# A change to a kernel

A Trainium2 kernel in raw Bass. Each change is traced through the code before it is run; then its result is given, and at the end why.

## The inputs

The reference program's inputs, by name, type and shape:

~~~text
x: float32 [1250, 512]
src: int32 [41250]
dst: int32 [41250]
edge_attr_8: float32 [41250, 8]
L0_gnn_ln_g: float32 [512]
L0_gnn_ln_b: float32 [512]
L0_gnn_Wq: float32 [512, 512]
L0_gnn_bq: float32 [512]
L0_gnn_Wk: float32 [512, 512]
L0_gnn_bk: float32 [512]
L0_gnn_Wv: float32 [512, 512]
L0_gnn_bv: float32 [512]
L0_gnn_W1: float32 [512, 512]
L0_gnn_b1: float32 [512]
L0_gnn_W2: float32 [512, 512]
L0_gnn_b2: float32 [512]
L0_mix_Wq: float32 [512, 512]
L0_mix_bq: float32 [512]
L0_mix_Wk: float32 [512, 512]
L0_mix_bk: float32 [512]
L0_mix_Wv: float32 [512, 512]
L0_mix_bv: float32 [512]
L0_mix_Wp: float32 [512, 512]
L0_mix_bp: float32 [512]
~~~

## The kernel

This version passes the check below. Parts that the changes do not touch are left out, as marked.

~~~python
import concourse.bass as bass
from concourse import mybir
from contextlib import ExitStack
F32 = mybir.dt.float32
BF16 = mybir.dt.bfloat16
I32 = mybir.dt.int32
U32 = mybir.dt.uint32
ALU = mybir.AluOpType
ACT = mybir.ActivationFunctionType
AX = mybir.AxisListType
N, D, H = 1250, 512, 8
HD = D // H
E = 41250
P = 128
NT = 10
NP = NT * P
LAST = N - (NT - 1) * P
KC = D // P
PIECES = ((0, 4), (4, 4), (8, 2))
HV = HD + 1
SCALE = HD ** -0.5
# ... lines 22 to 32 left out
CELLS = NP * COLS
# ... lines 34 to 50 left out
def cols_of(j):
    return PIECES[j][1] * P
# ... lines 53 to 55 left out
def emptied(k):
    return 16 * sum(PARTS[k % 4:k + 1:4])
class Count:
    def __init__(self, eng, sem):
        self.eng, self.sem, self.n = eng, sem, 0
    def inc(self, instruction):
        instruction.then_inc(self.sem, 1)
        self.n += 1
    def link(self, instruction):
        self.inc(instruction)
        self.eng.wait_ge(self.sem, self.n)
TAU = []
for _j, (_t0, _n) in enumerate(PIECES):
    TAU += [("x", _j, k) for k in range(KC)]
    TAU += [("k", _t0 + i) for i in range(_n)]
TAU_OF = {what: i for i, what in enumerate(TAU)}
PROJ = []
for _j, (_t0, _n) in enumerate(PIECES):
    PROJ += [("q", _j, m) for m in range(KC)] + [("k", _j, m) for m in range(KC)] + [("v", _t0 + i) for i in range(_n)]
for _j, (_t0, _n) in enumerate(PIECES):
# ... lines 76 to 86 stand in the diff
    ctx = ExitStack()
    with ctx:
        ctx.enter_context(nc.allow_non_contiguous_dma(reason="columns of biases; rows of edges"))
        def sb(name, shape, dt=F32):
            return ctx.enter_context(nc.sbuf_tensor(name, shape, dt))
        def sem(name):
            return ctx.enter_context(nc.semaphore(name))
        def dram(name, shape):
            return nc.dram_tensor(name, shape, F32).ap()
        w_tab = dram("w_tab", [CELLS, H])
        kv_rows = dram("kv_rows", [N, 2 * D])
        q_rows = dram("q_rows", [NP, D])
        state = dram("state", [NP, SW])
        XRES = sb("XRES", [P, NT, D])
        KT = sb("KT", [P, KC, N])
        QT = sb("QT", [P, KC, NP])
        V = sb("V", [P, NT, D])
        QMN = sb("QMN", [P, KC * NP])
        pay = sb("pay", [QL, RING, CJ, H])
        idx = sb("idx", [QL, NCH, CJ], U32)
        oc = sb("oc", [QL, NCH, CJ])
        dc = sb("dc", [QL, NCH, CJ])
        AR = sb("AR", [P, 21568])
        ident = sb("ident", [P, P])
# ... lines 111 to 118 left out
        cols = sb("cols", [P, 6, KC])
# ... lines 120 to 138 left out
        MX = [sb(f"MX{g}", [P, NT, H]) for g in range(3)]
        DG = [sb(f"DG{g}", [P, NT, H]) for g in range(3)]
        den = sb("den", [P, NT, H])
        nmx = sb("nmx", [P, 4, 2])
        fo = sb("fo", [P, 2, H])
        df = sb("df", [P, 2, H])
        rd = sb("rd", [P, 2, H])
        hot = sb("hot", [P, 48])
        down16 = sb("down16", [P, 48])
        dig = sb("dig", [P, 16])
        di = sb("di", [P, 8], I32)
        lmv = sb("lmv", [P, 2])
        lstat = sb("lstat", [P, 6])
        lr = sb("lr", [P, 2])
        idle = sb("idle", [1, 2])
        def ar(a, n, parts=P):
            return AR[0:parts, a:a + n]
        slot = [ar(2048 * i, 2048).rearrange("p (k n) -> p k n", k=KC) for i in range(4)]
        xnT = ar(8192, 5120).rearrange("p (k n) -> p k n", k=KC)
        x2T = [ar(13312 + 2048 * i, 2048).rearrange("p (k n) -> p k n", k=KC) for i in range(2)]
# ... lines 159 to 177 stand in the diff
        QM = QMN[:, :].rearrange("p (k n) -> p k n", k=KC)
        num = QMN[:, :].rearrange("p (t d) -> p t d", t=NT)
        key = QMN[0:QL, 0:NCH * WIN].rearrange("p (k w) -> p k w", w=WIN)
        r2B = QMN[:, 1760:3040]
        same = QMN[0:QL, 3040:3520].bitcast(BF16).rearrange("p (j h) -> p j h", j=CJ)
        loser = QMN[0:QL, 3520:3850].rearrange("p (k j) -> p k j", k=NCH)
        e1 = QMN[0:QL, 4000:4330]
        e2 = QMN[0:QL, 4330:4660]
        zeq = QMN[0:QL, 4330:4660].rearrange("p (k j) -> p k j", k=NCH)
        cell = QMN[0:QL, 4660:4990].rearrange("p (k j) -> p k j", k=NCH)
        oneslot = QMN[0:QL, 0:SLOTS * X].rearrange("p (s x) -> p s x", s=SLOTS)
        oc1 = QMN[0:QL, 4000:4160].rearrange("p (c s) -> p c s", c=NT)
        cum = QMN[0:QL, 4160:4320].rearrange("p (c s) -> p c s", c=NT)
        slm = QMN[0:QL, 4320:4480].rearrange("p (c s) -> p c s", c=NT)
        dmx = QMN[0:QL, 4480:4640].rearrange("p (c s) -> p c s", c=NT)
        tot = QMN[0:QL, 3040:3050]
        adj = QMN[0:QL, 3056:3066]
        sW = V[0:QL, 0:4, :].rearrange("p t d -> p (t d)")[:, 0:NCH * WIN].bitcast(I32).rearrange("p (k w) -> p k w", w=WIN)
        dW = V[0:QL, 4:8, :].rearrange("p t d -> p (t d)")[:, 0:NCH * WIN].bitcast(I32).rearrange("p (k w) -> p k w", w=WIN)
        dwin = KT[0:QL, 0:2, :].rearrange("p k n -> p (k n)")[:, 0:NCH * WIN].rearrange("p (k w) -> p k w", w=WIN)
# ... lines 198 to 227 left out
        bank = [ctx.enter_context(nc.psum_tensor(f"bank{i}", [P, 512], F32)) for i in range(8)]
# ... lines 229 to 237 left out
        s_mk_l, s_mv_l, s_mp_l, s_w1_l, s_w2_l, s_b2_l = (sem(n) for n in (
# ... lines 239 to 256 left out
        s_d, s_a, s_p = sem("dve_chain"), sem("act_chain"), sem("pool_chain")
# ... lines 258 to 262 left out
        s_r2p = sem("gain2_spread")
        s_r2b = sem("gain2_row_ready")
        s_xn = sem("normed")
        s_res = sem("residual_ready")
        s_tt = sem("transposed")
        s_ta = sem("transposes_taken")
        s_td = sem("inputs2_ready")
        s_pr = sem("projected")
        s_pf = [sem(f"projection_taken{i}") for i in range(4)]
        s_bp = sem("biases_folded")
        s_be = sem("biases_ready")
        s_krow = sem("k_rows_staged")
        s_kvst = [sem(f"kv_rows_stored{i}") for i in range(2)]
        s_vst = sem("v_rows_stored")
        s_mqn = sem("mix_q_min")
        s_mqe = sem("mix_q_parts")
        s_qm = sem("mix_q_ready")
        s_mkn = sem("mix_k_min")
        s_mke = sem("mix_k_exp")
# ... lines 282 to 287 stand in the diff
        s_ttr = sem("weighted_ready")
        s_nm = sem("shift_ready")
        s_exp = sem("exp_ready")
        s_t = sem("probs_transposed")
        s_ea = sem("even_probs_ready")
        s_ed = sem("odd_probs_ready")
        s_pv = sem("values_summed")
        s_vfa = sem("first_values_kept")
        s_vfd = sem("values_merged")
        s_df = sem("shift_change_ready")
        s_fo = sem("shift_factor_ready")
        s_r = sem("inverse_ready")
        s_fp = sem("factor_spread")
        s_fd = sem("factor_taken")
        s_rp = sem("inverse_spread")
        s_tb = sem("valuesT_ready")
        s_y = sem("y_ready")
        s_yd = sem("y_taken")
        s_var = sem("var_ready")
# ... lines 307 to 328 left out
        wv = lambda a: a.rearrange("(k p) n -> p k n", p=P)
# ... lines 330 to 337 left out
        def taken(eng, what):
            r = PROJ_OF[what]
            eng.wait_ge(s_pf[r % 4], r // 4 + 1)
        @block.sync
        def _(sp):
            tabz = w_tab.rearrange("(p r c) h -> p r (c h)", p=P, r=NT)
            wq = w_edge.rearrange("(k q j) h -> k q j h", k=NCH, q=QL)
            def load_edges():
                for a, to in ((src, sW), (dst, dW)):
                    sp.dma_start(to[:, 1:NCH, :], view(a, CE - HALO, ((CJ, QL), (CE, NCH - 1), (1, WIN)))).then_inc(s_edges, 16)
                    sp.dma_start(to[5:QL, 0, :], view(a, 5 * CJ - HALO, ((CJ, QL - 5), (1, WIN)))).then_inc(s_edges, 16)
                sp.wait_ge(s_pad, 1)
                for a, to in ((src, sW), (dst, dW)):
                    for q in range(5):
                        sp.dma_start(to[q:q + 1, 0, HALO - CJ * q:WIN], view(a, 0, ((1, 1), (1, CJ * (q + 1))))).then_inc(s_edges, 16)
            def empty(k):
                if k == 0:
                    sp.wait_ge(s_zt, 1)
                if k >= 4:
                    sp.wait_ge(s_empty[k % 4], emptied(k - 4))
# ... lines 358 to 360 left out
                for i in range(parts):
                    b, m = a * H + n // parts * i, n // parts
                    sp.dma_start(tabz[:, :, b:b + m], ztile[:, 0:m].unsqueeze(1).to_broadcast([P, NT, m])).then_inc(s_empty[k % 4], 16)
            def load_weights_of_edges(k):
                if k >= RING:
                    scattered(sp, k - RING + 1)
                sp.dma_start(pay[:, k % RING, :, :], wq[k]).then_inc(s_pay[k % 4], 16)
# ... lines 368 to 370 left out
            sp.dma_start(sWq, wv(Wq)).then_inc(s_w4[0], 16)
            load_weights_of_edges(1)
            empty(1)
            sp.dma_start(wchk, w_edge.rearrange("(p t) h -> p t h", p=QL)).then_inc(s_chk, 16)
            sp.dma_start(sWk, wv(Wk)).then_inc(s_w4[1], 16)
            load_weights_of_edges(2)
            load_weights_of_edges(3)
            empty(2)
            sp.dma_start(sWv, wv(Wv)).then_inc(s_w4[2], 16)
            empty(3)
            sp.dma_start(sMq, wv(mWq)).then_inc(s_w4[3], 16)
            for k in range(4, NCH):
                sp.wait_ge(s_pay[k % 4], 16 * (k // 4))
                load_weights_of_edges(k)
                empty(k)
            tabw = w_tab.rearrange("(t p c) h -> t p (c h)", p=P, c=COLS)
            def load_tile(w):
                g, c = w // NT, w % NT
                d0, n = GROUPS[g]
                if c == 0:
                    scattered(sp, READY[g])
                    if g == 2:
                        sp.wait_ge(s_xs, 16 * SLOTS)
                if w == 0:
                    sp.wait_ge(s_kv, NT)
                    sp.wait_ge(s_qm, 3 * KC)
                if w == 1:
                    sp.wait_ge(s_pr, len(PROJ))
                if w >= 2:
                    sp.wait_ge(s_ttr, 8 * (w - 1))
                sp.dma_start(Wt[w % 2][:, 0:n, :].rearrange("p d h -> p (d h)"), tabw[c, :, d0 * H:(d0 + n) * H]).then_inc(s_wl[w % 2], 16)
            def store(c):
                sp.wait_ge(s_fin, c + 1)
                r = rows_of(c)
                sp.dma_start(out[c * P:c * P + r, :], yo[c % 2][0:r, :]).then_inc(s_out[c % 2], 16)
            sp.wait_ge(s_flag, 1)
            with sp.If(sp.value_load(flag[0:1, 0:1], min_val=0, max_val=P) > 0):
                scattered(sp, NCH - 1)
                sp.wait_ge(s_xs, 16 * SLOTS)
            for w in range(NW):
                load_tile(w)
                if w >= 23:
                    store(w - 23)
            for c in range(7, NT):
                store(c)
            for i in range(2):
                sp.wait_ge(s_out[i], 16 * NT // 2)
        @block.gpsimd
        def _(pool):
            pool.memset(ztile[:, :], EMPTY).then_inc(s_zt, 1)
            pool.memset(ident[:, :], 0.0).then_inc(s_const, 1)
# ... lines 422 to 426 left out
            pool.affine_select(out=ident[:, :], in_=ident[:, :], compare_op=ALU.not_equal, fill=1.0,
# ... lines 428 to 459 left out
            def general():
                pool.wait_ge(s_g0, 1)
                pool.dma_start(state.rearrange("(t p) c -> p t c", p=P), g_init.unsqueeze(1).to_broadcast([P, NT, SW])).then_inc(s_gw, 16)
# ... lines 463 to 476 left out
                with pool.Fori(0, GT) as i:
# ... lines 478 to 489 left out
                    pool.indirect_dma_start(out=state, out_offset=bass.IndirectOffsetOnAxis(ap=g_wi, axis=0),
                                            in_=g_new, in_offset=None,
                                            bounds_check=NP - 1, oob_is_err=False).then_inc(s_gw, 16)
# ... lines 493 to 502 left out
            for i in range(2):
                pool.wait_ge(s_kvst[i], 16 * NT // 2)
            pool.wait_ge(s_vst, 16 * NT)
            pool.wait_ge(s_pr, len(PROJ))
# ... lines 507 to 516 left out
        def _(act):
            ch = Count(act, s_a)
            act.wait_ge(s_xpad, 1)
            for j, (t0, n) in enumerate(PIECES):
# ... lines 521 to 524 left out
                if j == 0:
                    for i, a in enumerate((ln_g, ln_b, bq, bk, mbq, b1)):
                        act.dma_start(cols[:, i, :], colv(a)).then_inc(s_col, 16)
            for i, a in enumerate((bv, mbk, mbv)):
                act.dma_start(bias_row[i][:, :], a.partition_broadcast(P)).then_inc(s_row, 16)
            def roots(j):
                t0, n = PIECES[j]
# ... lines 532 to 535 left out
            def residual(j):
                t0, n = PIECES[j]
# ... lines 538 to 540 left out
            def gain_row(j):
                t0, n = PIECES[j]
                act.wait_ge(s_r2p, j + 1)
                act.activation(r2B[:, t0 * P:(t0 + n) * P], bank[6][:, 0:n * P], ACT.Copy).then_inc(s_r2b, 1)
            def take_x(j):
                t0, n = PIECES[j]
                for k in range(KC):
                    tau = TAU_OF["x", j, k]
                    act.wait_ge(s_tt, tau + 1)
                    act.activation(xnT[:, k, t0 * P:(t0 + n) * P], bank[tau % 2][:, 0:n * P], ACT.Copy).then_inc(s_ta, 1)
            def take_q(j):
                t0, n = PIECES[j]
                for m in range(KC):
                    r = PROJ_OF["q", j, m]
                    act.wait_ge(s_pr, r + 1)
                    if j == 0 and m == 0:
                        act.wait_ge(s_be, 1)
                    act.activation(QT[:, m, t0 * P:(t0 + n) * P], bank[2 + r % 4][:, 0:n * P], ACT.Identity,
                                   bias=qbias[:, m:m + 1], scale=SCALE).then_inc(s_pf[r % 4], 1)
            def k_rows(t):
# ... lines 561 to 563 left out
                if t >= 2:
                    act.wait_ge(s_kvst[t % 2], 16 * (t // 2))
                act.activation(stg[t % 2][0:r, :], bank[tau % 2][0:r, :], ACT.Copy).then_inc(s_ta, 1)
                act.wait_ge(s_ta, tau + 1)
                act.dma_start(kv_rows[t * P:t * P + r, 0:D], stg[t % 2][0:r, :]).then_inc(s_kvst[t % 2], 16)
                taken(act, ("v", t))
# ... lines 570 to 576 left out
            for j in range(3):
# ... lines 578 to 584 left out
                t0, n = PIECES[j]
                for t in range(t0, t0 + n):
                    k_rows(t)
            act.wait_ge(s_pr, PROJ_OF["mq", 0, 0])
            act.dma_start(sMk, wv(mWk)).then_inc(s_mk_l, 16)
            act.dma_start(sMv, wv(mWv)).then_inc(s_mv_l, 16)
            act.dma_start(sMp, wv(mWp)).then_inc(s_mp_l, 16)
            act.mul(mqneg[:, :], cols[:, 4, :], -1.0).then_inc(s_a, 1)
            act.wait_ge(s_a, 1)
            def mix_q(j):
                t0, n = PIECES[j]
                for m in range(KC):
                    r = PROJ_OF["mq", j, m]
                    i = j * KC + m
                    act.wait_ge(s_pr, r + 1)
                    if i >= 2:
                        act.wait_ge(s_qm, i - 1)
                    act.activation(eQ[i % 2][:, 0:n * P], bank[2 + r % 4][:, 0:n * P], ACT.Relu, bias=mqneg[:, m:m + 1], scale=-1.0).then_inc(s_mqn, 1)
                    act.activation(rQ[i % 2][:, 0:n * P], bank[2 + r % 4][:, 0:n * P], ACT.Relu, bias=cols[:, 4, m:m + 1]).then_inc(s_pf[r % 4], 1)
                    act.wait_ge(s_mqn, i + 1)
                    act.activation(eQ[i % 2][:, 0:n * P], eQ[i % 2][:, 0:n * P], ACT.Exp, scale=-1.0).then_inc(s_mqe, 1)
# ... lines 606 to 618 stand in the diff
            for m in range(KC):
# ... lines 620 to 629 stand in the diff
                    act.activation(g_ex, g_df, ACT.Exp).then_inc(s_ga, 1)
                for c in range(NT):
                    act.wait_ge(s_gp, NT + 3 * GT + 2 * c + 1)
                    act.activation(g_q, bank[0][:, :], ACT.Copy).then_inc(s_ga, 1)
            act.wait_ge(s_flag, 1)
            with act.If(act.value_load(flag[0:1, 0:1], min_val=0, max_val=P) > 0):
                general()
            def exps(u):
                w, p = u // 4, u % 4
                g, c = w // NT, w % NT
                n = GROUPS[g][1]
                act.wait_ge(s_nm, u + 1)
                for hh in range(2):
                    act.activation(ws[u % 2][hh][:, 0:n], ws[u % 2][hh][:, 0:n], ACT.Exp, bias=nmx[:, u % 4, hh:hh + 1],
                                   accum_out=DG[g][:, c, 2 * p + hh:2 * p + hh + 1]).then_inc(s_exp, 1)
            def even_probs(u):
                g = u // 4 // NT
                nb = len(blocks(g))
                act.wait_ge(s_t, 2 * u + 1)
                if u >= 2:
                    act.wait_ge(s_pv, u - 1)
                act.activation(PT[u % 2][0][:, 0:nb * P], bank[2][:, 0:nb * P], ACT.Copy).then_inc(s_ea, 1)
            def keep(w):
                act.wait_ge(s_pv, 4 * w + 4)
                act.activation(num[:, w, :], bank[4 + w % 2][:, :], ACT.Copy).then_inc(s_vfa, 1)
# ... lines 655 to 657 left out
            def loser_k(c):
                act.wait_ge(s_kxp, c + 1)
                act.activation(KTx[c % 2][:, :, :].rearrange("p k n -> p (k n)"), bank[7][:, 0:KC * X], ACT.Copy).then_inc(s_kxe, 1)
# ... lines 661 to 678 left out
        def _(pe):
            mm = nc.tensor.matmul
            def spread(j):
                t0, n = PIECES[j]
# ... lines 683 to 685 left out
                for i in range(n):
                    last = mm(bank[6][:, i * P:(i + 1) * P], r2[:, t0 + i:t0 + i + 1].to_broadcast([P, P]), ident[:, :], start=True, stop=True)
# ... lines 688 to 691 left out
            def transpose_x(j):
                t0, n = PIECES[j]
                pe.wait_ge(s_xn, t0 + n)
                for k in range(KC):
                    tau = TAU_OF["x", j, k]
                    take(tau)
                    for i in range(n):
                        last = nc.tensor.transpose(bank[tau % 2][:, i * P:(i + 1) * P], ta[:, i, k * P:(k + 1) * P], ident[:, :])
                    last.then_inc(s_tt, 1)
            def proj(what):
                r = PROJ_OF[what]
                if r >= 4:
                    pe.wait_ge(s_pf[r % 4], r // 4)
                return bank[2 + r % 4]
            def fold(i):
# ... lines 707 to 712 left out
                if i < 2:
                    for m in range(KC):
                        for k in range(KC):
                            last = mm(bank[7][:, 4 * i + m:4 * i + m + 1], w[:, k, m * P:(m + 1) * P], cols[:, 1, k:k + 1], start=(k == 0), stop=(k == KC - 1))
                else:
                    for k in range(KC):
                        last = mm(bank[7][:, :], cols[:, 1, k:k + 1].to_broadcast([P, P]), w[:, k, :], start=(k == 0), stop=(k == KC - 1))
                last.then_inc(s_bp, 1)
            def qk(what, j, w, src_t):
                n = PIECES[j][1] * P
                for m in range(KC):
                    b = proj((what, j, m))
                    for k in range(KC):
                        last = mm(b[:, 0:n], w[:, k, m * P:(m + 1) * P], src_t(k), start=(k == 0), stop=(k == KC - 1))
                    last.then_inc(s_pr, 1)
            def row_proj(what, t, w, src_t):
                b = proj((what, t))
                for k in range(KC):
                    last = mm(b[:, :], src_t(k), w[:, k, :], start=(k == 0), stop=(k == KC - 1))
                last.then_inc(s_pr, 1)
            def k_rows(t):
# ... lines 734 to 736 left out
                for k in range(KC):
                    last = nc.tensor.transpose(bank[tau % 2][0:r, k * P:(k + 1) * P], KT[:, k, t * P:t * P + r], ident[:, :])
                last.then_inc(s_tt, 1)
            pe.wait_ge(s_const, 14)
            for j, (t0, n) in enumerate(PIECES):
# ... lines 742 to 752 left out
                for i in range(n):
                    row_proj("v", t0 + i, sWv, lambda k: x2T[j % 2][:, k, i * P:(i + 1) * P])
                for m in range(KC):
                    taken(pe, ("k", j, m))
                for i in range(n):
                    k_rows(t0 + i)
            def losers():
                pe.wait_ge(s_tot, 1)
                mm(bank[7][0:QL, 0:NT], tri[:, :], tot, start=True, stop=True)
                mm(bank[7][:, 16:16 + NT], ones[:, :], tot, start=True, stop=True).then_inc(s_base, 1)
                pe.wait_ge(s_hot, 1)
                for s in range(SLOTS):
                    last = mm(bank[7][0:X, 32:32 + NT], oneslot[:, s, :], dmx[:, :, s], start=(s == 0), stop=(s == SLOTS - 1))
# ... lines 766 to 768 left out
                mm(bank[7][0:1, 64:65], viol[:, 0:1], ones[:, 0:1], start=True, stop=True).then_inc(s_flagp, 1)
            losers()
            pe.wait_ge(s_w4[3], 16)
            def kv_sum(t):
                r = rows_of(t)
                taken(pe, ("mv", t))
                pe.wait_ge(s_km, t + 1)
                if t == 0:
                    pe.wait_ge(s_flag, 1)
                    pe.wait_ge(s_r2b, 3)
                for k in range(KC):
                    last = mm(bank[6 + k // 2][:, (k % 2) * 2 * HV:(k % 2 + 1) * 2 * HV], KM[t % 2][0:r, k * P:(k + 1) * P],
                              VM[t % 2][0:r, 2 * k:2 * k + 2, :], start=(t == 0 and k % 2 == 0), stop=(t == NT - 1 and k % 2 == 1))
                last.then_inc(s_kv, 1)
            for j, (t0, n) in enumerate(PIECES):
                if j == 0:
                    pe.wait_ge(s_ta, len(TAU))
                qk("mq", j, sMq, lambda k: xnT[:, k, t0 * P:(t0 + n) * P])
                if j == 0:
                    pe.wait_ge(s_mk_l, 16)
                    pe.wait_ge(s_mv_l, 16)
                for t in range(t0, t0 + n):
                    row_proj("mk", t, sMk, lambda k: xnT[:, k, t * P:(t + 1) * P])
                    row_proj("mv", t, sMv, lambda k: xnT[:, k, t * P:(t + 1) * P])
# ... lines 793 to 805 stand in the diff
                    if m == 0:
# ... lines 807 to 828 stand in the diff
                for c in range(NT):
                    if c:
                        pe.wait_ge(s_g0, c + 1)
                    for k in range(KC):
                        last = nc.tensor.transpose(bank[0][:, k * P:(k + 1) * P], QT[:, k, c * P:(c + 1) * P], ident[:, :])
                    last.then_inc(s_gp, 1)
                pe.wait_ge(s_g0, NT + 1)
                with pe.Fori(0, GT) as i:
                    pe.wait_ge(s_g1, i + 1)
                    mm(bank[0][0:QL, 0:QL], g_of.to_broadcast([QL, QL]), ident[0:QL, 0:QL], start=True, stop=True).then_inc(s_gp, 1)
                    pe.wait_ge(s_g2, i + 1)
                    for h in range(H):
                        last = mm(bank[1 + h // 4][0:QL, (h % 4) * QL:(h % 4 + 1) * QL], g_ws[:, h:h + 1].to_broadcast([QL, QL]), ident[0:QL, 0:QL], start=True, stop=True)
                    last.then_inc(s_gp, 1)
                    pe.wait_ge(s_g4, i + 1)
                    mm(bank[3][0:QL, :], g_eq, g_r[:, H:H + D], start=True, stop=True)
                    mm(bank[4][0:QL, 0:H], g_eq, g_r[:, 0:H], start=True, stop=True).then_inc(s_gp, 1)
                for c in range(NT):
                    pe.wait_ge(s_g6, c + 1)
                    if c:
                        pe.wait_ge(s_ga, GT + c)
                    for k in range(KC):
                        last = nc.tensor.transpose(bank[0][:, k * P:(k + 1) * P], g_prod[:, k * P:(k + 1) * P], ident[:, :])
# ... lines 852 to 855 left out
                    for k in range(KC):
                        last = mm(bank[1][:, :], g_q[:, k * P:(k + 1) * P], W12[:, k, :], start=(k == 0), stop=(k == KC - 1))
# ... lines 858 to 862 left out
            def scores(u):
# ... lines 864 to 875 left out
                for hh in range(2):
                    mm(bs[hh][:, 0:m], qs[hh], KT[64 * hh:64 * hh + 64, p, d0:d0 + m], start=True, stop=False)
                if g == 2:
                    for hh in range(2):
                        mm(bs[hh][:, m:n], qs[hh], KTx[c % 2][64 * hh:64 * hh + 64, p, :], start=False, stop=False)
                for hh in range(2):
                    mm(bs[hh][:, 0:n], identb[:, :], pen[w % 2][:, 0:n], start=False, stop=True).then_inc(s_s, 1)
            def transposes(u):
                g = u // 4 // NT
                for hh in range(2):
# ... lines 886 to 888 left out
                    for i, (a, rws, _) in enumerate(blocks(g)):
                        last = nc.tensor.transpose(bank[2 + hh][0:rws, i * P:(i + 1) * P], ws[u % 2][hh][:, a:a + rws], ident[:, :])
                    last.then_inc(s_t, 1)
            def values(u):
# ... lines 893 to 902 left out
                for i, (a, rws, t) in enumerate(bl):
                    for hh in range(2):
                        h = 2 * p + hh
                        v = V[0:rws, t, h * HD:(h + 1) * HD] if t is not None else KVx[c % 3][0:rws, D + h * HD:D + (h + 1) * HD]
                        last = mm(bank[4 + w % 2][64 * hh:64 * hh + 64, p * P:(p + 1) * P], v, PT[u % 2][hh][0:rws, i * P:(i + 1) * P],
                                  start=(i == 0), stop=(i == len(bl) - 1))
                last.then_inc(s_pv, 1)
            def spread_heads(f, done):
                for p in range(KC):
                    for hh in range(2):
                        last = mm(bank[7][64 * hh:64 * hh + 64, p * P:(p + 1) * P], f[:, 2 * p + hh:2 * p + hh + 1].to_broadcast([P, HD]), ident[:, :],
# ... lines 914 to 928 left out
            def ffn(c):
                pe.wait_ge(s_tb, c + 1)
                for k in range(KC):
                    last = mm(bank[7][:, :], tb[:, k * P:(k + 1) * P], W12[:, k, :], start=(k == 0), stop=(k == KC - 1))
                last.then_inc(s_y, 1)
            def loser_k(c):
# ... lines 935 to 938 left out
                for k in range(KC):
                    last = nc.tensor.transpose(bank[7][:, k * X:(k + 1) * X], KVx[c % 3][0:X, k * P:(k + 1) * P], ident[0:X, 0:X])
# ... lines 941 to 958 left out
        def _(dve):
# ... lines 960 to 972 left out
            def detect(k):
                span = view(key, key.offset + k * WIN + 1, (key.ap[0], (1, CJ), (1, HALO - 1)))
                ch.link(v.tensor_tensor(same, span, key[:, k, HALO:WIN].unsqueeze(2).to_broadcast([QL, CJ, HALO - 1]), ALU.is_equal))
# ... lines 976 to 978 left out
            def checks():
# ... lines 980 to 984 left out
                ch.link(v.tensor_tensor(dtmp, dc[:, :, :], limits[0:QL, :].unsqueeze(2).to_broadcast([QL, NCH, CJ]), ALU.is_ge))
# ... lines 986 to 992 left out
            def moments(j):
                t0, n = PIECES[j]
# ... lines 995 to 1002 left out
                ch.link(v.reciprocal(r1[:, a:b], sq[:, 0, a:b]))
# ... lines 1004 to 1007 left out
            def normed(j):
                t0, n = PIECES[j]
# ... lines 1010 to 1015 left out
                v.reciprocal(r2[:, t0:t0 + n], sq[:, 1, t0:t0 + n]).then_inc(s_r2, 1)
            def take_x(j):
                t0, n = PIECES[j]
                if j == 0:
                    dve.wait_ge(s_col, 96)
                if j == 2:
                    dve.wait_ge(s_pr, PROJ_OF["v", 3] + 1)
                dve.wait_ge(s_r2b, j + 1)
                for k in range(KC):
                    tau = TAU_OF["x", j, k]
                    dve.wait_ge(s_ta, tau + 1)
                    v.scalar_tensor_tensor(out=x2T[j % 2][:, k, 0:n * P], in0=xnT[:, k, t0 * P:(t0 + n) * P], scalar=cols[:, 0, k:k + 1],
                                           in1=r2B[:, t0 * P:(t0 + n) * P], op0=ALU.mult, op1=ALU.mult).then_inc(s_td, 1)
            def fold(i):
                dve.wait_ge(s_bp, i + 1)
                if i == 0:
                    ch.link(v.tensor_tensor(qbias[:, :], bank[7][:, 0:KC], cols[:, 2, :], ALU.add))
                    v.tensor_scalar(qbias[:, :], qbias[:, :], SCALE, None, ALU.mult).then_inc(s_be, 1)
                elif i == 1:
                    v.tensor_tensor(kbias[:, :], bank[7][:, KC:2 * KC], cols[:, 3, :], ALU.add).then_inc(s_be, 1)
# ... lines 1036 to 1039 left out
            def take_k(j, m):
                t0, n = PIECES[j]
                a, b = t0 * P, min((t0 + n) * P, N)
                r = PROJ_OF["k", j, m]
                dve.wait_ge(s_pr, r + 1)
                v.tensor_scalar(KT[:, m, a:b], bank[2 + r % 4][:, 0:b - a], kbias[:, m:m + 1], None, ALU.add).then_inc(s_pf[r % 4], 1)
            def take_v(t):
                r = PROJ_OF["v", t]
                dve.wait_ge(s_pr, r + 1)
                v.tensor_tensor(V[:, t, :], bank[2 + r % 4][:, :], bias_row[0][:, :], ALU.add).then_inc(s_pf[r % 4], 1)
            detect(0)
            dve.wait_ge(s_const, 14)
            v.tensor_copy(identb[:, :], ident[:, :])
# ... lines 1053 to 1092 left out
            for i, c in enumerate((dc, oc)):
# ... lines 1094 to 1113 left out
            ch.link(v.tensor_tensor(oc1, tc_.unsqueeze(1).to_broadcast([QL, NT, SLOTS]), iota[0:QL, 0:NT].unsqueeze(2).to_broadcast([QL, NT, SLOTS]), ALU.is_equal))
            ch.link(v.tensor_tensor(oc1, oc1, ok.unsqueeze(1).to_broadcast([QL, NT, SLOTS]), ALU.mult))
            ch.link(v.tensor_tensor_scan(flat(cum), flat(oc1), ones[:, 0:1].to_broadcast([QL, NT * SLOTS]), 0.0, ALU.add, ALU.mult))
# ... lines 1117 to 1119 left out
            ch.link(v.tensor_tensor(dmx, oc1, dl.unsqueeze(1).to_broadcast([QL, NT, SLOTS]), ALU.mult))
# ... lines 1121 to 1124 left out
            ch.link(v.tensor_tensor(slm, cum, adj.unsqueeze(2).to_broadcast([QL, NT, SLOTS]), ALU.add))
# ... lines 1126 to 1131 left out
            v.tensor_tensor(oneslot, sl.unsqueeze(2).to_broadcast([QL, SLOTS, X]), iota[0:QL, 0:X].unsqueeze(1).to_broadcast([QL, SLOTS, X]), ALU.is_equal).then_inc(s_hot, 1)
# ... lines 1133 to 1137 left out
            def mix_q(j):
                t0, n = PIECES[j]
                for m in range(KC):
                    i = j * KC + m
                    dve.wait_ge(s_mqe, i + 1)
                    taken(dve, ("mq", j, m))
                    v.tensor_tensor(QM[:, m, t0 * P:(t0 + n) * P], eQ[i % 2][:, 0:n * P], rQ[i % 2][:, 0:n * P], ALU.add).then_inc(s_qm, 1)
            def mix_k(t):
                r = PROJ_OF["mk", t]
                dve.wait_ge(s_pr, r + 1)
                v.tensor_tensor(zK, bank[2 + r % 4][:, :], bias_row[1][:, :], ALU.add).then_inc(s_pf[r % 4], 1)
                taken(dve, ("mk", t))
                v.tensor_scalar(eK, zK, 0.0, None, ALU.min).then_inc(s_mkn, 1)
                r = PROJ_OF["mv", t]
                dve.wait_ge(s_pr, r + 1)
                if t >= 2:
                    dve.wait_ge(s_kv, t - 1)
                v.tensor_tensor(VM[t % 2][:, :, 0:HD], bank[2 + r % 4][:, :].rearrange("p (h c) -> p h c", h=H),
                                bias_row[2][:, :].rearrange("p (h c) -> p h c", h=H), ALU.add).then_inc(s_pf[r % 4], 1)
                dve.wait_ge(s_mke, t + 1)
                v.scalar_tensor_tensor(out=KM[t % 2], in0=zK, scalar=0.0, in1=eK, op0=ALU.max, op1=ALU.add).then_inc(s_km, 1)
                dve.wait_ge(s_km, t + 1)
            dve.wait_ge(s_pr, PROJ_OF["v", NT - 1] + 1)
            for i in range(2):
                ch.link(v.memset(VM[i][:, :, HD:HV], 1.0))
            for j, (t0, n) in enumerate(PIECES):
                mix_q(j)
                for t in range(t0, t0 + n):
# ... lines 1166 to 1179 stand in the diff
            v.tensor_tensor(bias_row[0][:, :], bank[2 + r % 4][:, :], bias_row[0][:, :], ALU.add).then_inc(s_pf[r % 4], 1)
            taken(dve, ("ball",))
            ch.link(v.tensor_tensor(bias_row[0][:, :], bias_row[0][:, :], bias_row[1][:, :], ALU.add))
            dve.wait_ge(s_res, NT)
            for t in range(NT):
# ... lines 1185 to 1202 stand in the diff
                over = lambda a: a.unsqueeze(2).to_broadcast([QL, H, HD])
                ch2 = Count(dve, s_g0)
                v.memset(g_init[:, 0:H], FLOOR)
                ch2.inc(v.memset(g_init[:, H:SW], 0.0))
                for c in range(NT):
                    dve.wait_ge(s_gp, c + 1)
                    if c:
                        dve.wait_ge(s_gq, 16 * c)
                    ch2.inc(v.tensor_copy(g_q, bank[0][:, :]))
                dve.wait_ge(s_gl, 48)
                per = 14
                with dve.Fori(0, GT) as i:
                    gc.n = i * per
                    dve.wait_ge(s_gw, i * 16 + 16)
                    v.tensor_copy(g_of, g_src[:, bass.ds(i, 1)])
                    v.tensor_copy(g_o, g_src[:, bass.ds(i, 1)])
                    v.tensor_copy(g_d, g_dst[:, bass.ds(i, 1)]).then_inc(s_g1, 1)
                    dve.wait_ge(s_gp, i * 3 + (NT + 1))
                    gc.link(v.tensor_scalar(g_eq, bank[0][0:QL, 0:QL], g_of, None, ALU.is_equal))
                    v.tensor_scalar(g_pen, g_eq, -1.0, BIG, ALU.add, ALU.mult)
# ... lines 1223 to 1231 left out
                    for b in range(2):
                        gc.link(v.tensor_tensor(g_b[:, 4 * b:4 * b + 4, :], bank[1 + b][0:QL, 0:4 * QL].rearrange("p (h e) -> p h e", h=4),
                                                g_pen.unsqueeze(1).to_broadcast([QL, 4, QL]), ALU.add))
# ... lines 1235 to 1248 left out
                for c in range(NT):
                    dve.wait_ge(s_gf, 16 * c + 16)
                    gc.link(v.tensor_scalar(g_rec, g_st[:, H:2 * H], 1e-16, None, ALU.add))
                    gc.link(v.reciprocal(g_rec, g_rec))
                    if c:
                        dve.wait_ge(s_gp, NT + 3 * GT + 2 * c)
                    v.tensor_tensor(heads(g_prod), heads(g_st[:, 2 * H:SW]), g_rec.unsqueeze(2).to_broadcast([P, H, HD]), ALU.mult).then_inc(s_g6, 1)
                    dve.wait_ge(s_gp, NT + 3 * GT + 2 * c + 2)
                    v.tensor_tensor(XRES[:, c, :], bank[1][:, :], XRES[:, c, :], ALU.add).then_inc(s_g7, 1)
                for k in range(KC):
                    last = v.memset(W12[:, k, :], 0.0)
# ... lines 1260 to 1272 left out
            def weighted(u):
# ... lines 1274 to 1285 left out
                v.tensor_scalar(nmx[:, u % 4, :], MX[g][:, c, 2 * p:2 * p + 2], -1.0, None, ALU.mult).then_inc(s_nm, 1)
# ... lines 1287 to 1297 left out
            def merge(w):
# ... lines 1299 to 1301 left out
                before = den if g == 2 else DG[0]
                ch.link(v.tensor_tensor(den[:, c, :], before[:, c, :], fo[:, w % 2, :], ALU.mult))
                ch.link(v.tensor_tensor(den[:, c, :], den[:, c, :], DG[g][:, c, :], ALU.add))
                if g == 2:
                    ch.link(v.tensor_scalar(den[:, c, :], den[:, c, :], 1e-16, None, ALU.add))
                    v.reciprocal(rd[:, w % 2, :], den[:, c, :]).then_inc(s_r, 1)
                to = tm if g == 2 else num[:, c, :]
# ... lines 1309 to 1311 left out
                v.tensor_tensor(to, bank[7][:, :], num[:, c, :], ALU.mult).then_inc(s_fd, 1)
                dve.wait_ge(s_fd, w - NT + 1)
                dve.wait_ge(s_pv, 4 * w + 4)
                v.tensor_tensor(to, bank[4 + w % 2][:, :], to, ALU.add).then_inc(s_vfd, 1)
# ... lines 1316 to 1328 left out
            def final(c):
                dve.wait_ge(s_sqr, c + 1)
                ch.link(v.reciprocal(lr[:, 1:2], lr[:, 0:1]))
# ... lines 1332 to 1350 left out
                ch.link(v.tensor_tensor(dig[:, 9:11], dig[:, 9:11], dig[:, 11:12].to_broadcast([P, 2]), ALU.mult))
# ... lines 1352 to 1387 left out
_OUTS = [((N, D), 'float32')]
def kernel(**inputs):
# ... lines 1390 to 1399 left out
    for i, (shape, dtype) in enumerate(_OUTS):
# ... lines 1401 to 1404 left out
    got = tuple(r.results[0][f"out_{i}_dram"] for i in range(len(_OUTS)))
    return got[0]
~~~

## The check

Each version is built for the chip and then run in the instruction-level simulator with its race detector on. The run must end, and the outputs must be finite and agree with the reference within bounds. A version can fail by a data race, a semaphore race, a deadlock, NaN or inf, wrong values, a read of memory that it has not written, or a refusal by the build. The simulator fills memory that was never written with NaN and refuses most reads of bytes that still belong to an earlier tile.

## Change 1, to the kernel above

~~~diff
--- before.py
+++ after.py
@@ -76,11 +76,10 @@
     PROJ += [("mq", _j, m) for m in range(KC)]
     for i in range(_n):
         PROJ += [("mk", _t0 + i), ("mv", _t0 + i)]
-PROJ += [("w1t", m) for m in range(KC)] + [("w12", m) for m in range(KC)] + [("ball",)]
-for _j, (_t0, _n) in enumerate(PIECES):
-    for k in range(KC):
-        PROJ += [("ma", _j, k), ("mb", _j, k)]
-    PROJ += [("my", _t0 + i) for i in range(_n)]
+PROJ += [("ball",)] + [("w1t", m) for m in range(KC)] + [("den", j) for j in range(3)] + [("kvt",)]
+PROJ += [("w12", m) for m in range(KC)] + [("kvw", k) for k in range(KC)]
+PROJ += [("zs", j, k) for j in range(2) for k in range(KC)] + [("my", i) for i in range(4)]
+PROJ += [("zs", 2, k) for k in range(KC)] + [("my", i) for i in range(4, NT)]
 PROJ_OF = {what: i for i, what in enumerate(PROJ)}
 def gps_layer(nc, x, src, dst, w_edge, ln_g, ln_b, Wq, bq, Wk, bk, Wv, bv, W1, b1, W2, b2,
               mWq, mbq, mWk, mbk, mWv, mbv, mWp, mbp, out):
@@ -159,19 +158,22 @@
         ta = ar(17408, 2048).rearrange("p (t d) -> p t d", t=4)
         stg = [ar(19520 + 512 * i, 512) for i in range(2)]
         KM = [ar(13312 + 512 * i, 512) for i in range(2)]
-        VM = [ar(14336 + 520 * i, 520).rearrange("p (h c) -> p h c", h=H) for i in range(2)]
-        zK = ar(19520, 512)
-        eK = ar(20032, 512)
+        VM = [ar((14336, 19456)[i], 520).rearrange("p (h c) -> p h c", h=H) for i in range(2)]
+        zK = ar(19976, 512)
+        eK = ar(20488, 512)
         eQ = [ar(17408 + 1024 * i, 512) for i in range(2)]
         rQ = [ar(17920 + 1024 * i, 512) for i in range(2)]
-        valT = ar(8192, 2048).rearrange("p (k n) -> p k n", k=KC)
+        KVW = ar(8192, 2048).rearrange("p (k n) -> p k n", k=KC)
         W1T = ar(10240, 2048).rearrange("p (k n) -> p k n", k=KC)
-        rec = [ar(13312 + 512 * i, 512) for i in range(2)]
         sWq, sWk, sWv, sMq = slot
         sMk, sMv, sMp, sW1 = slot[0], slot[1], slot[2], slot[3]
-        sW2, W12 = slot[0], slot[1]
+        sW2 = ar(14856, 2048).rearrange("p (k n) -> p k n", k=KC)
+        W12 = slot[1]
         kvBD = ar(12288, 512).rearrange("p (k n) -> p k n", k=KC)
-        ksBD = ar(12800, 512).rearrange("p (k n) -> p k n", k=KC)
+        kvT = ar(12800, 512).rearrange("p (k n) -> p k n", k=KC)
+        ksE = ar(17408, KC * H).rearrange("p (k h) -> p k h", k=KC)
+        pick = ar(17440, 512, H).rearrange("p (k n) -> p k n", k=KC)
+        zT = ar(17952, NP, H)
         iota_i = ar(20544, 330).bitcast(I32)
         steps1250 = ar(20874, 330)
         lists = ar(21204, 10 * SLOTS, QL).rearrange("p (i s) -> p i s", s=SLOTS)
@@ -282,6 +284,7 @@
         s_km = sem("mix_k_ready")
         s_kv = sem("mix_kv_summed")
         s_kve = sem("mix_kv_ready")
+        s_z = sem("mix_z_ready")
         s_wl = [sem(f"tile_loaded{i}") for i in range(2)]
         s_pen = sem("mask_ready")
         s_s = sem("scores_ready")
@@ -606,13 +609,15 @@
             def mix_k(t):
                 act.wait_ge(s_mkn, t + 1)
                 act.activation(eK, eK, ACT.Exp).then_inc(s_mke, 1)
+            act.wait_ge(s_pr, PROJ_OF["v", NT - 1] + 1)
+            act.dma_start(sW2, wv(W2)).then_inc(s_w2_l, 16)
             for j, (t0, n) in enumerate(PIECES):
                 mix_q(j)
+                if j == 2:
+                    act.wait_ge(s_pr, PROJ_OF["mq", 2, KC - 1] + 1)
+                    act.dma_start(sW1, wv(W1)).then_inc(s_w1_l, 16)
                 for t in range(t0, t0 + n):
                     mix_k(t)
-            act.wait_ge(s_pr, PROJ_OF["mv", NT - 1] + 1)
-            act.dma_start(sW1, wv(W1)).then_inc(s_w1_l, 16)
-            act.dma_start(sW2, wv(W2)).then_inc(s_w2_l, 16)
             act.wait_ge(s_km, NT)
             act.dma_start(bias_row[0][:, :], b2.partition_broadcast(P)).then_inc(s_b2_l, 16)
             act.dma_start(bias_row[1][:, :], mbp.partition_broadcast(P)).then_inc(s_b2_l, 16)
@@ -620,10 +625,14 @@
                 r = PROJ_OF["w1t", m]
                 act.wait_ge(s_pr, r + 1)
                 act.activation(W1T[:, m, :], bank[2 + r % 4][:, :], ACT.Copy).then_inc(s_pf[r % 4], 1)
-            for m in range(KC):
-                r = PROJ_OF["w12", m]
-                act.wait_ge(s_pr, r + 1)
-                act.activation(W12[:, m, :], bank[2 + r % 4][:, :], ACT.Copy).then_inc(s_pf[r % 4], 1)
+            r = PROJ_OF["kvt",]
+            act.wait_ge(s_pr, r + 1)
+            act.activation(kvT.rearrange("p k n -> p (k n)"), bank[2 + r % 4][:, :], ACT.Copy).then_inc(s_pf[r % 4], 1)
+            for what, to in (("w12", W12), ("kvw", KVW)):
+                for m in range(KC):
+                    r = PROJ_OF[what, m]
+                    act.wait_ge(s_pr, r + 1)
+                    act.activation(to[:, m, :], bank[2 + r % 4][:, :], ACT.Copy).then_inc(s_pf[r % 4], 1)
             def general():
                 with act.Fori(0, GT) as i:
                     act.wait_ge(s_g3, i + 1)
@@ -793,13 +802,28 @@
                     if t:
                         kv_sum(t - 1)
             kv_sum(NT - 1)
+            pe.wait_ge(s_w2_l, 16)
+            b = proj(("ball",))
+            for k in range(KC):
+                last = mm(b[:, :], cols[:, 5, k:k + 1].to_broadcast([P, P]), sW2[:, k, :], start=(k == 0), stop=(k == KC - 1))
+            last.then_inc(s_pr, 1)
             pe.wait_ge(s_w1_l, 16)
             for m in range(KC):
                 b = proj(("w1t", m))
                 for i in range(KC):
                     last = nc.tensor.transpose(b[:, i * P:(i + 1) * P], sW1[:, i, m * P:(m + 1) * P], ident[:, :])
                 last.then_inc(s_pr, 1)
-            pe.wait_ge(s_w2_l, 16)
+            pe.wait_ge(s_kve, 1)
+            pe.wait_ge(s_qm, KC * 3)
+            for j, (t0, n) in enumerate(PIECES):
+                b = proj(("den", j))
+                for k in range(KC):
+                    last = mm(b[0:H, 0:n * P], ksE[:, k, :], QM[:, k, t0 * P:(t0 + n) * P], start=(k == 0), stop=(k == KC - 1))
+                last.then_inc(s_pr, 1)
+            b = proj(("kvt",))
+            for k in range(KC):
+                last = nc.tensor.transpose(b[:, k * P:(k + 1) * P], kvBD[:, k, :], ident[:, :])
+            last.then_inc(s_pr, 1)
             for m in range(KC):
                 b = proj(("w12", m))
                 for k in range(KC):
@@ -807,22 +831,34 @@
                         taken(pe, ("w1t", k))
                     last = mm(b[:, :], W1T[:, k, m * P:(m + 1) * P], sW2[:, k, :], start=(k == 0), stop=(k == KC - 1))
                 last.then_inc(s_pr, 1)
-            b = proj(("ball",))
+            pe.wait_ge(s_mp_l, 16)
+            taken(pe, ("kvt",))
             for k in range(KC):
-                last = mm(b[:, :], cols[:, 5, k:k + 1].to_broadcast([P, P]), sW2[:, k, :], start=(k == 0), stop=(k == KC - 1))
-            last.then_inc(s_pr, 1)
-            pe.wait_ge(s_kve, 1)
-            pe.wait_ge(s_qm, KC * 3)
-            pe.wait_ge(s_mp_l, 16)
-            for j, (t0, n) in enumerate(PIECES):
+                b = proj(("kvw", k))
+                mm(b[:, :], kvT[:, k, :], sMp[:, k, :], start=True, stop=True).then_inc(s_pr, 1)
+            def scale_q(j):
+                t0, n = PIECES[j]
+                pe.wait_ge(s_z, j + 1)
                 for k in range(KC):
-                    for what, block_ in (("ma", kvBD), ("mb", ksBD)):
-                        b = proj((what, j, k))
-                        mm(b[:, 0:n * P], block_[:, k, :], QM[:, k, t0 * P:(t0 + n) * P], start=True, stop=True).then_inc(s_pr, 1)
-                for k in range(KC):
-                    taken(pe, ("ma", j, k))
-                for i in range(n):
-                    row_proj("my", t0 + i, sMp, lambda k: valT[:, k, i * P:(i + 1) * P])
+                    b = proj(("zs", j, k))
+                    mm(b[:, 0:n * P], pick[:, k, :], zT[:, t0 * P:(t0 + n) * P], start=True, stop=True).then_inc(s_pr, 1)
+            def mixed(t0, n):
+                for t in range(t0, t0 + n):
+                    row_proj("my", t, KVW, lambda k: QM[:, k, t * P:(t + 1) * P])
+            scale_q(0)
+            for k in range(KC):
+                taken(pe, ("kvw", k))
+            scale_q(1)
+            for k in range(KC):
+                taken(pe, ("zs", 0, k))
+            mixed(0, 4)
+            scale_q(2)
+            for k in range(KC):
+                taken(pe, ("zs", 1, k))
+            mixed(4, 4)
+            for k in range(KC):
+                taken(pe, ("zs", 2, k))
+            mixed(8, 2)
             for i in range(4):
                 pe.wait_ge(s_pf[i], (len(PROJ) + 3 - i) // 4)
             def general():
@@ -1166,14 +1202,16 @@
                     mix_k(t)
             dve.wait_ge(s_kv, NT)
             v.memset(kvBD, 0.0)
-            ch.link(v.memset(ksBD, 0.0))
+            ch.link(v.memset(ksE, 0.0))
             for b in range(2):
                 got = bank[6 + b][:, 0:4 * HV].rearrange("p (k c) -> p k c", k=2)
                 for a in range(2):
                     q = slice(64 * a, 64 * a + 64)
                     v.tensor_copy(kvBD[q, 2 * b:2 * b + 2, 64 * a:64 * a + 64], got[q, :, HV * a:HV * a + HD])
-                    last = v.tensor_copy(ksBD[q, 2 * b:2 * b + 2, 64 * a:64 * a + 64], got[q, :, HV * a + HD:HV * a + HV].to_broadcast([64, 2, HD]))
-            last.then_inc(s_kve, 1)
+                    for k in range(2):
+                        h = 4 * b + 2 * k + a
+                        v.tensor_copy(ksE[q, 2 * b + k, h:h + 1], got[q, k, HV * a + HD:HV * a + HV])
+            v.tensor_copy(pick.rearrange("p k (a c) -> p (k a) c", a=2), ident[0:H, 0:H].unsqueeze(2).to_broadcast([H, H, HD])).then_inc(s_kve, 1)
             dve.wait_ge(s_b2_l, 32)
             r = PROJ_OF["ball",]
             dve.wait_ge(s_pr, r + 1)
@@ -1185,18 +1223,27 @@
                 last = v.tensor_tensor(XRES[:, t, :], XRES[:, t, :], bias_row[0][:, :], ALU.add)
             ch.link(last)
             for j, (t0, n) in enumerate(PIECES):
-                if j:
-                    dve.wait_ge(s_pr, PROJ_OF["my", t0 - 1] + 1)
+                r = PROJ_OF["den", j]
+                dve.wait_ge(s_pr, r + 1)
+                v.reciprocal(zT[:, t0 * P:(t0 + n) * P], bank[2 + r % 4][0:H, 0:n * P]).then_inc(s_pf[r % 4], 1)
+                taken(dve, ("den", j))
+                v.memset(nmx[0:1, 0, 0:1], 0.0).then_inc(s_z, 1)
+            def scale_q(j):
+                t0, n = PIECES[j]
                 for k in range(KC):
-                    ra, rb = PROJ_OF["ma", j, k], PROJ_OF["mb", j, k]
-                    dve.wait_ge(s_pr, rb + 1)
-                    v.reciprocal(rec[k % 2][:, 0:n * P], bank[2 + rb % 4][:, 0:n * P]).then_inc(s_pf[rb % 4], 1)
-                    taken(dve, ("mb", j, k))
-                    v.tensor_tensor(valT[:, k, 0:n * P], bank[2 + ra % 4][:, 0:n * P], rec[k % 2][:, 0:n * P], ALU.mult).then_inc(s_pf[ra % 4], 1)
+                    r = PROJ_OF["zs", j, k]
+                    dve.wait_ge(s_pr, r + 1)
+                    v.tensor_tensor(QM[:, k, t0 * P:(t0 + n) * P], bank[2 + r % 4][:, 0:n * P], QM[:, k, t0 * P:(t0 + n) * P], ALU.mult).then_inc(s_pf[r % 4], 1)
+            def mixed(t0, n):
                 for t in range(t0, t0 + n):
                     r = PROJ_OF["my", t]
                     dve.wait_ge(s_pr, r + 1)
                     v.tensor_tensor(XRES[:, t, :], bank[2 + r % 4][:, :], XRES[:, t, :], ALU.add).then_inc(s_pf[r % 4], 1)
+            scale_q(0)
+            scale_q(1)
+            mixed(0, 4)
+            scale_q(2)
+            mixed(4, 6)
             def general():
                 gc = Count(dve, s_gd)
                 heads = lambda a: a.rearrange("p (h d) -> p h d", h=H)
~~~

### Trace

1. Inventory, in the diff's order.
- `PROJ` tail: now ball, w1t, den×3, kvt, w12, kvw, zs(0), zs(1), my 0-3, zs(2), my 4-9, rotating over banks 2-5 and `s_pf`.
- AR views: `VM[1]`, `zK`, `eK`, `sW2` move. `KVW`, `kvT`, `ksE`, `pick`, `zT` are new. `valT`, `rec`, `ksBD` go.
- `s_z` is added.
- ACT: the W2 load moves before the mix and the W1 load into piece 2. Copies for kvt and kvw are added.
- PE: ball moves first, then den, kvt, kvw, zs, and my on `QM`.
- DVE: `ksE` and `pick` builds, reciprocals into `zT`, and scaling of `QM` in place.

2. AR in words. Slots are 0-8192, `KVW` 8192-10240, `W1T` 10240-12288, `kvBD` 12288-12800, `kvT` 12800-13312, `KM` 13312-14336, `VM[0]` 14336-14856, `sW2` 14856-16904. `ksE` is 17408-17440, `pick` 17440-17952, `zT` 17952-19232, `VM[1]` 19456-19976, `zK` 19976-20488, `eK` 20488-21000. Two new overlaps stand out: `VM[1]` on `stg` (19520-20544), and `eK` on `iota_i` and `steps1250` (20544-21204). The readers of `iota_i` and `steps1250` are left out.

3. Does PE order match `PROJ`? PE issues ball, w1t 0-3, den 0-2, kvt, w12, kvw, `scale_q(0)`, `scale_q(1)`, `mixed(0, 4)`, `scale_q(2)`, `mixed(4, 4)`, `mixed(8, 2)`. That is the list. Each `proj` waits `s_pf[r % 4] >= r // 4`, so an increment for r+4 cannot precede the one for r, although ACT and DVE share these semaphores. The counts stay unambiguous.

4. Do the consumers cycle? DVE sets `s_kve`, takes ball, adds into `XRES`, takes den 0-2, raises `s_z`, then takes zs(0), zs(1), my 0-3, zs(2), my 4-9. ACT takes w1t, kvt, w12, kvw. ball needs only `s_w2_l`, which ACT issued before the mix. den(0) needs `s_kve`, raised before DVE waits for ball. Nothing in this ring waits on its own successor.

5. Algebra. `kvT[:, k, :]` is the transpose of a `kvBD` block, so `mm(kvT, sMp)` gives kvBD·Mp. With `QM` as lhsT the row projection gives QMᵀ·kvBD·Mp, the old product before division. In `ksE`, h = 4b+2k+a sits in chunk 2b+k, and 2(2b+k)+a agrees. b=0, k=0, a=1 gives head 1; b=1, k=1, a=1 gives head 7. `pick` spreads head 2k+a over 64 columns, so the zs bank holds the per-head inverse and scaling `QM` rows by it is equivalent. Shapes are [8, 512] for pieces 0 and 1 and [8, 256] for piece 2, and each output fits one bank.

6. In-place `QM`. zs(j) follows all den matmuls on PE, and DVE waits for its `s_pr` before writing. PE takes zs(0) before my 0-3, zs(1) before my 4-7 and zs(2) before my 8-9. `kvw` is taken before the first `mixed`. For `zT`, `taken(dve, ("den", j))` precedes the memset that raises `s_z`, so the reciprocal has completed. Those reads are ordered.

7. `sW2` load. Its bytes were `x2T`. ACT waits `PROJ_OF["v", NT - 1] + 1`, after the last q, k and v readers. `VM[1]` no longer lies there and `VM[0]` ends at 14856. W1 goes into slot 3, last read by mq, and waits for mq(2, 3). Both loads begin safely with respect to earlier users.

8. What comes later onto these bytes? The sync queue is unchanged: for w == 0 it waits `s_kv >= 10` and `s_qm >= 12`, plus the scatter count and flag, and only for w == 1 does it wait `s_pr >= len(PROJ)`. Then it writes `Wt[0]`. The view line of `Wt` is left out, so its place has to be bounded from printed facts.

9. Size. NW is 30 (stores follow from w = 23 to 29, then c = 7 on), hence three groups over 1250 destinations. The widest has at least 417, so a `Wt` buffer takes at least 417·8 = 3336 words. Could it be its own tensor? `XRES`, `KT`, `QT`, `V`, `QMN` and `AR` sum to 5120+5000+5120+5120+5120+21568 = 47048 words. The Trainium skill's SBUF page gives about 208 KiB usable, 53248 words, leaving 6200. Three bias rows (1536), idx, oc and dc (990), and `pay` at 240 words a ring slot, with at least four slots loaded up front, leave under 2800. So `Wt` shares other memory. `KT`, `QT`, `V`, `XRES` and `num` in `QMN` are live in attention, which points to AR.

10. Where in AR was it safe before? Old readers after `s_kv` covered slots 0-8192, `valT`, `W1T`, `kvBD`, `ksBD` and `rec`, up to 14336. Only 14336-21568 was free after exactly `s_kv` (KM, VM, zK, eK) and `s_qm` (eQ, rQ), which matches the two waits. In the new layout that range also holds `sW2` to 16904 and `ksE`, `pick`, `zT` from 17408 to 19232. The longest stretch clear of them is 19232-21568, 2336 words, less than 3336. Any such placement of the buffer meets `sW2` or `zT`.

11. Is it ordered? `sW2` is read by ball and w12, both after `kv_sum(NT - 1)`, which raises `s_kv` to 10. `zT` is written after den and read through zs(2). Neither lies behind anything the w == 0 load waits for. The flag and scatter counts come from the edge work. The DMA may therefore write those bytes while PE reads W2 or DVE writes `zT`. The suspicion stays open as an unordered pair.

12. The `stg` overlap. DVE now does `v.memset(VM[i][:, :, HD:HV], 1.0)` for i = 1 at 19456+, behind `s_pr >= PROJ_OF["v", 9] + 1`. The staged k rows 8 and 9 are copied and stored by ACT after the v projections, and `s_pr` says nothing of that. Formerly `VM[1]` was at 14856, and `zK` touched `stg` only after `mix_q(0)`. Whether left-out DVE lines 1133-1137 hold a wait on `s_kvst` cannot be seen. This is a second possible race, unsettled.

13. Weighing. Arithmetic, bank rotation and the semaphore cycle hold. The ranked fault is the first tile load into AR, whose waits guarded the old mix buffers only, against the new `sW2`, `ksE`, `pick` and `zT` lifetimes. Next is `VM[1]` on `stg`. Both are unordered accesses. The placement of `Wt` is inferred from space, so some doubt remains; the forecast is that the race detector reports a data race.

Verdict before the run: it fails with a data race (chance of passing: 21 in 100).

### Result

The version failed with a data race.

~~~text
RaceCondition: Single-core race (core 0)
WRITE(AR) without proper synchronization with prior op READ(AR) that updates kv_rows_stored0 to 80, but this WRITE only waited on kv_rows_stored0 >= 48. The prior op is SDMA packets on HWDGE queue of Activation (qActDynamicHW) engines 0,1,2,3,4,5,6,7,8,9,10,11,12,13,14,15 (#29 on engine 0).
Prior Instruction I-1782 : ACT DMACopy wait:S[transposes_taken]>=21 out=[dt.float32@kv_rows_set+1048576:[[1024, 128], [1, 512]]] in=[dt.float32@AR_set+19520:[[21568, 128], [1, 512]]] queue=qActDynamicHW mode=Copy oob_is_err=True cce_op=AluOpType.bypass single_packet=False ant_dge_precooked=True  update:S[kv_rows_stored0]+=16
Current Instruction I-7877 : DVE Memset wait:S[dve_chain]>=156 out=[dt.float32@AR_set+19520:[[21568, 128], [65, 8]]] mode=Const constant=1065353216  update:S[dve_chain]++1
~~~

## Trying a fix

Step 12 found it: the DVE memset of `VM[1]` at 19520 meets the store of k row tile 8 from `stg[0]`, which brings `kv_rows_stored0` to 80, while DVE is ordered only after `kv_rows_stored0` >= 48. DVE must await both stores. Steps 10-11's likely tile race needs `s_pr` through zs(2).

~~~diff
--- before.py
+++ after.py
@@ -398,4 +398,5 @@
                     sp.wait_ge(s_kv, NT)
                     sp.wait_ge(s_qm, 3 * KC)
+                    sp.wait_ge(s_pr, PROJ_OF["zs", 2, KC - 1] + 1)
                 if w == 1:
                     sp.wait_ge(s_pr, len(PROJ))
@@ -1196,4 +1197,5 @@
             dve.wait_ge(s_pr, PROJ_OF["v", NT - 1] + 1)
             for i in range(2):
+                dve.wait_ge(s_kvst[i], 16 * NT // 2)
                 ch.link(v.memset(VM[i][:, :, HD:HV], 1.0))
             for j, (t0, n) in enumerate(PIECES):
~~~

Five stores on each semaphore make 80, so the memset follows every read of `stg`. ACT issues them without needing the mix, so no cycle arises. The first tile load now follows the last readers of `sW2`, `ksE`, `pick` and `zT`; no projection needs that load. What remains is `eK` over `iota_i` and `steps1250`, whose readers are left out, and any fault the first stop hid. A pass is more likely than not. Chance of passing: 76 in 100.

The patched version passed the check.

The run confirms that the patched version, not run on a chip, passes. Waiting on `s_kvst[0]` cures the reported race. "Both" is too much for it: the memset's words lie in `stg[0]` alone, so `s_kvst[1]` adds order there. The w == 0 wait rests on a guess at `Wt`'s left-out place, was not tested alone, and gives up the first tile load's overlap with the projections through zs(2).

## Why change 1 failed

The Trainium skill's DMA page states that only a completion semaphore's full increment shows that a whole DMA is done. The count of `s_pr` that the memset awaits is raised by the v projection of tile 9, which PE issues before the transposes of k tile 8, so it says nothing of the store that still reads `stg`. Before the change the ones column of `VM[1]` lay at 14920 to 15375, outside `stg`, so no wait for the store was needed. A chip is exposed too: a late store could put 1.0 into `kv_rows` in place of K values. How often that happens was not run.

The trace in hindsight. The forecast of a data race was right, but the fault ranked first was another one: the first tile load of steps 8-11. Step 12 held the reported pair, left it "unsettled", and step 13 put it second. The result settles step 12's doubt: no left-out DVE line waits for the full count before the memset.

Step 4, "ball needs only `s_w2_l`", is false: `proj(("ball",))` also waits on `s_pf`.

Step 9, "`pay` at 240 words a ring slot", is false. The printed views give `NCH * CJ` = 330 and `CJ * (HALO - 1)` = 960, and neither `HALO - CJ * q` at q = 4 nor `5 * CJ - HALO` may be negative, so `CJ` is 15 and a slot takes 120 words. Four slots then leave 3194 words in that sum, still under 3336, so the step's conclusion that `Wt` shares other memory stands.

Steps 9-10 infer the place of `Wt` from space, and no message proves it. The patched version does not have that fault as traced, because w == 0 waits for `PROJ_OF["zs", 2, KC - 1] + 1`, after the PE reads of `sW2`, `ksE`, `pick` and `zT`. The failing version with the `s_kvst` wait alone was not run.

To carry over. When a buffer view is moved inside a shared arena, take its first write, even a one-column memset, and find what orders it after every store that may still read those bytes. That can be a wait for the store's full completion count, or for the full count of a later DMA that runs on the same rings, since a later packet's write there comes after an earlier packet's read. A projection count gives that order only where the projection itself comes after such a wait.
